# A change to a kernel

A Trainium2 kernel in Tile. Each change is traced through the code before it is run; then its result is given, and at the end why.

## The inputs

The reference program's inputs, by name, type and shape:

~~~text
x: float32 [8, 96, 64, 64]
L0_conv_in_proj_w: float32 [384, 96]
L0_conv_conv_w: float32 [192, 1, 4]
L0_conv_conv_b: float32 [192]
L0_conv_x_proj_w: float32 [38, 192]
L0_conv_dt_proj_w: float32 [192, 6]
L0_conv_dt_proj_b: float32 [192]
L0_conv_A_log: float32 [192, 16]
L0_conv_D: float32 [192]
L0_conv_out_proj_w: float32 [96, 192]
L0_conv_ln_gamma: float32 [96]
L0_conv_ln_beta: float32 [96]
L1_attn_Wqkv: float32 [96, 288]
L1_attn_bqkv: float32 [288]
L1_attn_Wff: float32 [96, 96]
L1_attn_bff: float32 [96]
L1_ffn_W1: float32 [384, 96]
L1_ffn_b1: float32 [384]
L1_ffn_W2: float32 [96, 384]
L1_ffn_b2: float32 [96]
~~~

## The kernel

This version passes the check below.

~~~python
from contextlib import ExitStack
import concourse.bass as bass
import concourse.tile as tile
from concourse import mybir
from concourse.masks import make_identity
from concourse._compat import with_exitstack
F32 = mybir.dt.float32
F32R = mybir.dt.float32r
F16 = mybir.dt.float16
F8 = mybir.dt.float8e5
AF = mybir.ActivationFunctionType
ALU = mybir.AluOpType
C = 96
NS = 16
NJ = 3
NG = 4
NU = NJ * NG * 2
T = 512
NK = T // 128
HID = 384
RANK = 6
POOLED = (2, 3, 10, 11)
POOLED_G = 1
SILU = 10
ROWS_B = (16, 18, 20, 22)
AHEAD = 3
STEPS = {
    0: "F0 F1",
    1: "F0 F1 P",
    2: "F1 | F0 G0",
    3: "E P F1 | F0 G6",
    4: "E F1 | G6",
    5: "E P | F1 W0 G6",
    6: "F0 | E W0 G6",
    7: "F0 P | W0 G6",
    8: "E F0 P | W0 G6",
    9: "E F0 P F1 | W0 G0 G1 G2 G3 G4 G5 G6",
    10: "| P",
    11: "F0 E",
    12: "F0 E | P",
    13: "P E F0",
    14: "P F0 | E F1",
    15: "F1 E F0 P | G5",
    16: "| E F1 F0 W1 P",
    17: "P | F1 W1",
    18: "P P | W1 F1",
    19: "E P | W1",
    20: "E F0 P | W1 F1",
    21: "F1 P | E",
    22: "F1 P E",
    23: "F1 P | E F0",
}
@with_exitstack
def tile_mamba_linear_attention_ffn(
    ctx: ExitStack,
    tc: tile.TileContext,
    x: bass.AP,
    in_proj_w: bass.AP,
    conv_w: bass.AP,
    conv_b: bass.AP,
    x_proj_w: bass.AP,
    dt_proj_w: bass.AP,
    dt_proj_b: bass.AP,
    A_log: bass.AP,
    D: bass.AP,
    out_proj_w: bass.AP,
    ln_gamma: bass.AP,
    ln_beta: bass.AP,
    Wqkv: bass.AP,
    bqkv: bass.AP,
    Wff: bass.AP,
    bff: bass.AP,
    W1: bass.AP,
    b1: bass.AP,
    W2: bass.AP,
    b2: bass.AP,
    out: bass.AP,
):
    nc = tc.nc
    B, _, L = x.shape
    NP = B // 2
    NCH = L // T
    PSUM = bass.MemoryType.PSUM
    const = ctx.enter_context(tc.tile_pool(name="const", bufs=1))
    p1 = ctx.enter_context(tc.tile_pool(name="p1", bufs=1))
    p2 = ctx.enter_context(tc.tile_pool(name="p2", bufs=2))
    dram = ctx.enter_context(tc.tile_pool(name="dram", bufs=2, space=bass.MemoryType.DRAM))
    ps_all = ctx.enter_context(tc.tile_pool(name="ps_all", bufs=1, space=PSUM))
    def view(t, shape):
        n = 1
        for d in shape[1:]:
            n *= d
        t = t.rearrange("p a t -> p (a t)")[0 : shape[0], 0:n]
        if len(shape) == 3:
            t = t.rearrange("p (a b) -> p a b", a=shape[1])
        elif len(shape) == 4:
            t = t.rearrange("p (a b c) -> p a b c", a=shape[1], b=shape[2])
        return t
    def psum(tag="mp"):
        return ps_all.tile([128, T], F32, tag=tag, name=tag, bufs=2 if tag == "cc" else 1)
    ident = const.tile([128, 128], F32, name="ident")
    make_identity(nc, ident)
    mhalf = const.tile([128, 8], F32, name="mhalf")
    nc.vector.memset(mhalf, -0.5)
    def rsqrt(out_, var, eps):
        nc.gpsimd.tensor_scalar_add(out_, var, eps)
        nc.gpsimd.tensor_tensor(
            out_, out_, mhalf[0 : out_.shape[0], 0 : out_.shape[1]], op=ALU.pow
        )
    gn = {}
    def chain_g(p, ahead=1):
        st = p1.tile([C, 2, NCH, 6], F32, tag="gnst", name="gnst")
        def load(c):
            if ahead > 1:
                t = p2.tile([128, 2, T], F32, tag="dbu", name="xg", bufs=AHEAD + 1)[0:C]
            else:
                t = p1.tile([C, 2, T], F32, tag="xg", name="xg")
            nc.sync.dma_start(
                t, x[2 * p : 2 * p + 2, :, c * T : (c + 1) * T].rearrange("b c t -> c b t")
            )
            return t
        loaded = [load(c) for c in range(ahead)]
        yield
        for c in range(NCH):
            t = loaded.pop(0)
            for b in range(2):
                nc.vector.bn_stats(st[:, b, c, :], t[:, b, :])
            if c + ahead < NCH:
                loaded.append(load(c + ahead))
            yield
        mv = p2.tile([C, 2, 2], F32, tag="gnmv", name="gnmv")
        for b in range(2):
            nc.vector.bn_aggr(mv[:, b, :], st[:, b].rearrange("p c s -> p (c s)"))
        mean = p2.tile([C, 2], F32, tag="gnmean", name="gnmean")
        rstd = p2.tile([C, 2], F32, tag="gnrstd", name="gnrstd")
        dev = p2.tile([C, 2], F32, tag="gndev", name="gndev")
        m0 = p2.tile([C, 2], F32, tag="gnm0", name="gnm0")
        nmr = p2.tile([C, 2], F32, tag="gnnmr", name="gnnmr")
        nc.vector.tensor_copy(m0, mv[:, :, 0])
        yield
        ps = psum("mE")
        nc.tensor.matmul(ps[0:C, 0:2], lhsT=groups, rhs=m0, start=True, stop=True)
        yield
        nc.vector.tensor_scalar_mul(mean, ps[0:C, 0:2], 1.0 / 3.0)
        nc.vector.tensor_sub(dev, m0, mean)
        nc.vector.tensor_mul(dev, dev, dev)
        nc.vector.tensor_add(dev, dev, mv[:, :, 1])
        yield
        ps = psum("mE")
        nc.tensor.matmul(ps[0:C, 0:2], lhsT=groups, rhs=dev, start=True, stop=True)
        yield
        nc.vector.tensor_scalar_mul(dev, ps[0:C, 0:2], 1.0 / 3.0)
        rsqrt(rstd, dev, 1e-5)
        yield
        nc.vector.scalar_tensor_tensor(nmr, mean, -1.0, rstd, ALU.mult, ALU.mult)
        gn[p] = (rstd, nmr)
    first_g = chain_g(0, AHEAD + 1)
    next(first_g)
    def blocks(name, size, n, value):
        t = const.tile([C, n, size], F32, name=name)
        nc.vector.memset(t, value)
        nc.gpsimd.affine_select(
            out=t, in_=t, pattern=[[-size, n], [0, size]], compare_op=ALU.is_ge,
            fill=0.0, base=0, channel_multiplier=1,
        )
        nc.gpsimd.affine_select(
            out=t, in_=t, pattern=[[size, n], [0, size]], compare_op=ALU.is_ge,
            fill=0.0, base=size - 1, channel_multiplier=-1,
        )
        return t.rearrange("p n s -> p (n s)")
    groups = blocks("groups", 3, 32, 1.0)
    heads = blocks("heads", 16, 6, 0.25)
    sel = const.tile([128, NG, 2, 128], F32R, name="sel")
    for g in range(NG):
        for b in range(2):
            sn = view(p2.tile([128, 2, T], F32, tag="hs", name="sn", bufs=3), [128, NG, 32])
            for q in range(2):
                rows = slice(64 + 32 * q, 96 + 32 * q)
                nc.vector.memset(sn[rows], 1.0)
                nc.gpsimd.affine_select(
                    out=sn[rows], in_=sn[rows], pattern=[[-1, NG], [0, 32]],
                    compare_op=ALU.is_equal, fill=0.0, base=-(16 * b + 4 * g),
                    channel_multiplier=1,
                )
            nc.vector.tensor_copy(sel[64:128, g, b], sn[64:128].rearrange("p n e -> p (n e)"))
    ssum = const.tile([128, 32], F32, name="ssum")
    for n in range(NG):
        rows = slice(32 * n, 32 * n + 32)
        nc.vector.tensor_copy(ssum[rows], ident[rows, rows])
    gamma = const.tile([128, C], F32, name="gamma")
    nc.sync.dma_start(gamma, ln_gamma.unsqueeze(0).to_broadcast([128, C]))
    idb = const.tile([C + 1, C], F32, name="idb")
    nc.vector.tensor_copy(idb[0:C], ident[0:C, 0:C])
    nc.sync.dma_start(idb[C : C + 1], ln_beta.unsqueeze(0))
    xr = const.tile([C + 1, 2, T], F32, name="xr")
    nc.vector.memset(xr[C : C + 1], 1.0)
    cb = const.tile([128, NJ], F32, name="cb")
    dtb = const.tile([128, NJ], F32, name="dtb")
    dvec = const.tile([128, NJ], F32, name="dvec")
    aneg = const.tile([128, 2 * NJ, NG], F32, name="aneg")
    alog = view(p2.tile([128, 2, T], F32, tag="hs", name="alog", bufs=3), [128, 2 * NJ, NS])
    b1q = const.tile([128, 3], F32, name="b1q")
    b2q = const.tile([C, 1], F32, name="b2q")
    cw = const.tile([C, 2, 4], F32, name="cw")
    with nc.allow_non_contiguous_dma(reason="small per-channel vectors"):
        for h in range(2):
            rows = slice(64 * h, 64 * h + 64)
            nc.scalar.dma_start(cb[rows], conv_b.rearrange("(j p) -> p j", p=64))
            nc.scalar.dma_start(dtb[rows], dt_proj_b.rearrange("(j p) -> p j", p=64))
            nc.scalar.dma_start(dvec[rows], D.rearrange("(j p) -> p j", p=64))
        for n in range(NG):
            nc.scalar.dma_start(
                alog[32 * n : 32 * n + 32], A_log.rearrange("(i e) s -> e i s", e=32)
            )
        nc.scalar.dma_start(b1q, b1.rearrange("(m p) -> p m", p=128))
        nc.scalar.dma_start(b2q, b2.unsqueeze(1))
        nc.scalar.dma_start(cw, conv_w.rearrange("(g p) o k -> p g (o k)", p=C))
    for n in range(NG):
        rows = slice(32 * n, 32 * n + 32)
        nc.scalar.activation(
            aneg[rows], alog[rows].rearrange("e i (g n) -> e i g n", n=NG)[:, :, :, n], AF.Exp
        )
    nc.vector.tensor_scalar_mul(aneg, aneg, -1.0)
    wk = const.tile([C, 4, 2 * C], F32, name="wk")
    wz = const.tile([C, 2 * C], F32, name="wz")
    xpT = const.tile([128, NJ, C], F32, name="xpT")
    dtT = const.tile([2 * RANK, NJ, 128], F32, name="dtT")
    woT = const.tile([128, NJ, 2, C], F32, name="woT")
    nc.vector.memset(woT, 0.0)
    dd = const.tile([128, NJ, 128], F32, name="dd")
    wqkv = const.tile([C + 1, 3 * C], F32, name="wqkv")
    wqT = const.tile([C, C + 1], F32, name="wqT")
    wff = const.tile([C, C], F32, name="wff")
    bffr = const.tile([C + 1, C], F32, name="bffr")
    w1T = const.tile([C, HID], F8, name="w1T")
    w2T = const.tile([128, 3, C], F8, name="w2T")
    nc.sync.dma_start(wqkv[0:C], Wqkv)
    nc.sync.dma_start(wqkv[C : C + 1], bqkv.unsqueeze(0))
    nc.sync.dma_start(wff, Wff)
    nc.sync.dma_start(bffr[C : C + 1], bff.unsqueeze(0))
    def passing(shape, name):
        t = p2.tile([128, 2, T], F32, tag="pr", name=name, bufs=4)
        return view(t, shape)
    wn = passing([C, 4, C], "wn")
    nc.sync.dma_start(wn, in_proj_w.rearrange("(g p) c -> p g c", p=C))
    for k in range(4):
        ps = psum()
        for g in range(2):
            ws = view(p2.tile([128, 2, T], F32, tag="hs", name="ws", bufs=3), [C, C])
            nc.vector.tensor_scalar_mul(ws, wn[:, g, :], cw[:, g, k : k + 1])
            nc.tensor.transpose(ps[0:C, g * C : (g + 1) * C], ws, ident[0:C, 0:C])
        nc.vector.tensor_copy(wk[:, k, :], ps[0:C, 0 : 2 * C])
    ps = psum()
    for g in range(2):
        nc.tensor.transpose(ps[0:C, g * C : (g + 1) * C], wn[:, 2 + g, :], ident[0:C, 0:C])
    nc.vector.tensor_copy(wz, ps[0:C, 0 : 2 * C])
    xn = passing([C, NJ, 128], "xn")
    nc.vector.memset(xn, 0.0)
    dn = passing([128, NJ, 2 * RANK], "dn")
    nc.vector.memset(dn, 0.0)
    xsrc = x_proj_w.rearrange("r (j e) -> r j e", e=64)
    with nc.allow_non_contiguous_dma(reason="small weights"):
        for h in range(2):
            cols = slice(64 * h, 64 * h + 64)
            for to, of, n in ((0, 0, RANK), (32, RANK, NS), (64, RANK + NS, NS)):
                nc.sync.dma_start(
                    xn[to + n * h : to + n * h + n, :, cols], xsrc[of : of + n]
                )
            nc.scalar.dma_start(
                dn[cols, :, RANK * h : RANK * h + RANK],
                dt_proj_w.rearrange("(j p) r -> p j r", p=64),
            )
    for j in range(NJ):
        ps = psum()
        nc.tensor.transpose(ps[:, 0:C], xn[:, j, :], ident[0:C, 0:C])
        nc.tensor.transpose(ps[0 : 2 * RANK, C : C + 128], dn[:, j, :], ident)
        nc.vector.tensor_copy(xpT[:, j, :], ps[:, 0:C])
        nc.vector.tensor_copy(dtT[:, j, :], ps[0 : 2 * RANK, C : C + 128])
        nc.vector.tensor_scalar_mul(dd[:, j, :], ident, dvec[:, j : j + 1])
    on = passing([C, NJ, 2, 64], "on")
    for h in range(2):
        nc.sync.dma_start(on[:, :, h, :], out_proj_w.rearrange("c (j e) -> c j e", e=64))
    ps = psum()
    for j in range(NJ):
        nc.tensor.transpose(
            ps[:, j * C : (j + 1) * C], on[:, j].rearrange("p h e -> p (h e)"),
            ident[0:C, 0:C],
        )
    for h in range(2):
        rows = slice(64 * h, 64 * h + 64)
        nc.vector.tensor_copy(
            woT[rows, :, h, :], ps[rows, 0 : NJ * C].rearrange("p (j c) -> p j c", c=C)
        )
    ps = psum()
    nc.tensor.transpose(ps[0:C, 0 : C + 1], wqkv[:, 0:C], ident[0 : C + 1, 0 : C + 1])
    nc.vector.tensor_copy(wqT, ps[0:C, 0 : C + 1])
    w1n = passing([128, 3, C], "w1n")
    nc.sync.dma_start(w1n, W1.rearrange("(m p) c -> p m c", p=128))
    ps = psum()
    for m in range(3):
        nc.tensor.transpose(ps[0:C, m * 128 : (m + 1) * 128], w1n[:, m, :], ident)
    nc.vector.tensor_copy(w1T, ps[0:C, 0:HID], saturate=False)
    w2n = passing([C, HID], "w2n")
    nc.sync.dma_start(w2n, W2)
    ps = psum()
    for m in range(3):
        nc.tensor.transpose(
            ps[:, m * C : (m + 1) * C], w2n[:, m * 128 : (m + 1) * 128], ident[0:C, 0:C]
        )
    nc.vector.tensor_copy(
        w2T.rearrange("p m c -> p (m c)"), ps[:, 0 : 3 * C], saturate=False
    )
    b8 = p1.tile([128, 4], F8, tag="b8", name="b8")
    nc.vector.tensor_copy(b8[:, 0:3], b1q, saturate=False)
    nc.vector.tensor_copy(b8[0:C, 3:4], b2q, saturate=False)
    nc.vector.tensor_copy(b1q, b8[:, 0:3])
    nc.vector.tensor_copy(b2q, b8[0:C, 3:4])
    t1e = const.tile([128, 2 * NK, C + 1], F32, name="t1e")
    nc.vector.memset(t1e[:, :, C : C + 1], 1.0)
    waiting = {}
    def later(kind, work):
        if kind in waiting:
            waiting[kind].append(work)
        else:
            work()
    def now(kind):
        for work in waiting[kind]:
            work()
        waiting[kind].clear()
    def norm_stats(src, n, tag):
        mv = p2.tile([128, n, 2], F32, tag=f"mv{tag}", name="mv")
        rstd = p2.tile([128, n], F32, tag=f"rs{tag}", name="rs")
        nmr = p2.tile([128, n], F32, tag=f"nm{tag}", name="nm")
        st = p2.tile([128, n, 6], F32, tag=f"st{tag}", name="st")
        for i in range(n):
            nc.vector.bn_stats(st[:, i, :], src[:, i, :])
        for i in range(n):
            nc.vector.bn_aggr(mv[:, i, :], st[:, i, :])
        def ends():
            nc.gpsimd.tensor_scalar_mul(nmr, mv[:, :, 0], -1.0)
            rsqrt(rstd, mv[:, :, 1], 1e-5)
            nc.gpsimd.tensor_mul(nmr, nmr, rstd)
        later("norms", ends)
        return rstd, nmr
    def normalise(dst, src, norm, q):
        nc.scalar.activation(
            dst, src, AF.Identity, bias=norm[1][:, q : q + 1], scale=norm[0][:, q : q + 1]
        )
    x_next = {}
    def load_x(p, c):
        t = p1.tile([C, 2, T + 3], F32, tag="x", name="x")
        h = 3 if c else 0
        if not c:
            nc.gpsimd.memset(t[:, :, 0:3], 0.0)
        nc.sync.dma_start(
            t[:, :, 3 - h : T + 3],
            x[2 * p : 2 * p + 2, :, c * T - h : (c + 1) * T].rearrange("b c t -> c b t"),
        )
        x_next[p, c] = t
    def chain_p(p, c, s, after):
        rstd, nmr = gn[p]
        xt = x_next.pop((p, c))
        u = p1.tile([C, 2, T + 3], F32, tag="u", name="u")
        for b in range(2):
            nc.scalar.activation(
                u[:, b, :], xt[:, b, :], AF.Identity,
                bias=nmr[:, b : b + 1], scale=rstd[:, b : b + 1],
            )
            if c == 0:
                nc.gpsimd.memset(u[:, b, 0:3], 0.0)
            if not b:
                yield
        if after:
            load_x(*after)
        yield
        def conv(j, ps, part):
            for k in range(2 * part, 2 * part + 2):
                for b in range(2):
                    nc.tensor.matmul(
                        ps[64 * b : 64 * b + 64, :], lhsT=wk[:, k, 64 * j : 64 * j + 64],
                        rhs=u[:, b, k : k + T], start=(k == 0), stop=(k == 3),
                    )
        def proj_z(j):
            ps = psum()
            for b in range(2):
                nc.tensor.matmul(
                    ps[64 * b : 64 * b + 64, :], lhsT=wz[:, 64 * j : 64 * j + 64],
                    rhs=u[:, b, 3 : T + 3], start=True, stop=True,
                )
            return ps
        xm = zs = None
        for j in range(NJ):
            if j:
                nc.scalar.activation(xm[:, j - 1, :], ps, AF.Identity, bias=cb[:, j - 1 : j])
            ps = psum()
            conv(j, ps, 0)
            yield
            conv(j, ps, 1)
            yield
            if not j:
                xm = s["xm"] = p2.tile([128, NJ, T], F32, tag="xm", name="xm")
        nc.scalar.activation(xm[:, NJ - 1, :], ps, AF.Identity, bias=cb[:, NJ - 1 : NJ])
        zs = s["zs"] = p2.tile([128, NJ, T], F32, tag="zs", name="zs")
        for j in range(NJ):
            ps = proj_z(j)
            yield
            nc.scalar.copy(zs[:, j, :], ps)
        yield
        nc.scalar.activation(xm, xm, AF.Silu)
        nc.scalar.activation(zs, zs, AF.Silu)
        yield
        dbl = p1.tile([C, T], F32, tag="dbl", name="dbl")
        ps = psum()
        for j in range(NJ):
            nc.tensor.matmul(
                ps[0:C, :], lhsT=xpT[:, j, :], rhs=xm[:, j, :],
                start=(j == 0), stop=(j == NJ - 1),
            )
        yield
        nc.scalar.copy(dbl, ps[0:C, :])
        cs = s["cs"] = p2.tile([128, T], F32R, tag="cs", name="cs")
        nc.scalar.copy(cs[64:96], ps[64:96, :])
        later(
            "others",
            lambda: nc.gpsimd.tensor_sub(cs[96:128], dbl[64:96], cs[64:96].bitcast(F32)),
        )
        bd = s["bd"] = dram.tile([4 * NS, T], F32, tag="bd", name="bd")
        nc.sync.dma_start(bd, dbl[32:96, :])
        delta = p1.tile([128, NJ, T], F32, tag="delta", name="delta")
        for j in range(NJ):
            ps = psum()
            nc.tensor.matmul(
                ps, lhsT=dtT[:, j, :], rhs=dbl[0 : 2 * RANK, :], start=True, stop=True
            )
            yield
            nc.scalar.activation(delta[:, j, :], ps, AF.Identity, bias=dtb[:, j : j + 1])
        nc.scalar.activation(delta, delta, AF.Softplus)
        yield
        for part in ((0,), (1, 2)):
            for j in part:
                ld = s["ld", j] = dram.tile([128, T], F32, tag=f"ld{j}", name="ld")
                nc.sync.dma_start(ld, delta[:, j, :])
            def inputs(part=part):
                for j in part:
                    du = p2.tile([128, T], F32, tag="du1", name="du")
                    nc.gpsimd.tensor_mul(du, delta[:, j, :], xm[:, j, :])
                    lu = s["lu", j] = dram.tile([128, T], F32, tag=f"lu{j}", name="lu")
                    nc.sync.dma_start(lu, du)
            later("others", inputs)
            if part == (0,):
                yield
    def spread(s, j):
        for to, of in (("du", "lu"), ("dl", "ld")):
            t = s[to, j] = p2.tile([128, 4, T], F32, tag=to, name=to)
            for n in range(NG):
                nc.sync.dma_start(
                    t[32 * n : 32 * n + 32],
                    s[of, j].rearrange("(q e) t -> e q t", e=32),
                )
    def rows(s, to, of, g):
        t = s[to, g] = p2.tile([128, 2, T], F32, tag=to, name=to, bufs=NG if to == "b" else 1)
        for n in range(NG):
            nc.sync.dma_start(
                t[32 * n : 32 * n + 32],
                s["bd"][of : of + 2 * NS].rearrange("(b n) t -> n b t", b=2)[NG * g + n]
                .unsqueeze(0)
                .to_broadcast([32, 2, T]),
            )
    def rows_b(s, g):
        rows(s, "b", 0, g)
    def where(u):
        return u // (2 * NG), (u // 2) % NG, u % 2
    def products_b(s, u):
        j, g, b = where(u)
        dbu = s["dbu", u] = p2.tile([128, 2, T], F32, tag="dbu", name="dbu", bufs=AHEAD + 1)
        nc.gpsimd.tensor_mul(
            dbu, s["du", j][:, 2 * b : 2 * b + 2, :],
            s["b", g][:, b, :].unsqueeze(1).to_broadcast([128, 2, T]),
        )
    def rows_c(s, u):
        j, g, b = where(u)
        if u in POOLED:
            return
        cc = s["cc", u] = ps_all.tile([128, T], F32, tag="cc", name="cc", bufs=2)
        nc.tensor.matmul(
            cc, lhsT=sel[64:128, g, b], rhs=s["cs"][64:128, :], start=True, stop=True
        )
    def decay(s, u, h, bank=None):
        if ("da", u, h) in s:
            return
        j, g, b = where(u)
        da = psum(bank) if bank else ps_all.tile([128, T], F32, tag="da", name="da", bufs=2)
        s["da", u, h] = da
        nc.scalar.activation(
            da, s["dl", j][:, 2 * b + h, :], AF.Exp, scale=aneg[:, 2 * j + h, g : g + 1]
        )
    state = {}
    def sums(s, u):
        j, g, _ = where(u)
        for b in range(2):
            pr = s.pop(("pr", u - 1 + b))
            for h in range(2):
                q = 64 * b + 32 * h
                nc.tensor.matmul(
                    s["y"][q : q + 32, :], lhsT=ssum, rhs=pr[:, h, :],
                    start=False, stop=(g == NG - 1),
                )
    def skip(s, j):
        s["y"] = ps_all.tile([128, T], F32, tag="y", name="y", bufs=1)
        nc.tensor.matmul(
            s["y"], lhsT=dd[:, j, :], rhs=s["xm"][:, j, :], start=True, stop=False
        )
    def gate(s, j):
        zs = s["zs"][:, j, :]
        nc.vector.tensor_mul(zs, s["y"], zs)
    def unit(s, prev, nxt, first, u, steps):
        def at(v):
            return (s, v) if v < NU else (nxt, v - NU)
        if u - 1 in POOLED:
            pooled(s, u - 1)
        if u:
            nc.scalar.copy(state["new"][:, u - 1, :], s.pop(("hs", u - 1))[:, :, T - 1])
        else:
            if prev is not None:
                nc.scalar.copy(state["new"][:, NU - 1, :], prev.pop(("hs", NU - 1))[:, :, T - 1])
            state["last"] = state.get("new")
            state["new"] = p2.tile([128, NU, 2], F32, tag="state", name="state")
        to, v = at(u + 1)
        if to is not None:
            rows_c(to, v)
        if u % 2 == 0 and (u or prev is not None) and (u - 1) not in POOLED:
            sums(s if u else prev, (u or NU) - 1)
        now("norms")
        steps(u, 0)
        to, v = at(u + AHEAD)
        if to is not None:
            products_b(to, v)
        hs = s["hs", u] = p2.tile([128, 2, T], F32, tag="hs", name="hs", bufs=3)
        dbu = s.pop(("dbu", u))
        to, v = at(u + 1)
        for h in range(2):
            nc.vector.tensor_tensor_scan(
                hs[:, h, :], s.pop(("da", u, h)), dbu[:, h, :],
                0.0 if first else state["last"][:, u, h : h + 1], ALU.mult, ALU.add,
            )
            if to is not None:
                decay(to, v, h)
        now("others")
        new = u % (2 * NG) == 1
        if new and u > 1:
            gate(s, u // (2 * NG) - 1)
        elif new and prev is not None:
            gate(prev, NJ - 1)
        if u == SILU and (nxt is not None):
            for h in range(2):
                decay(s, u + 2, h, ("mp", "mE")[h])
        steps(u, 1)
        if u - 4 in POOLED and u % 2:
            sums(s, u - 4)
        if new:
            skip(s, u // (2 * NG))
        if u in POOLED:
            return
        pr = s["pr", u] = p2.tile([128, 2, T], F32, tag="pr", name="pr", bufs=4)
        nc.vector.tensor_mul(
            pr, hs, s.pop(("cc", u)).unsqueeze(1).to_broadcast([128, 2, T])
        )
    def pooled(s, u):
        j, g, b = where(u)
        pr = s["pr", u] = p2.tile([128, 2, T], F32, tag="pq", name="pr")
        nc.gpsimd.tensor_mul(
            pr, s["hs", u], s["c", g][:, b, :].unsqueeze(1).to_broadcast([128, 2, T])
        )
    gram = {}
    kept = {}
    def chain_e(p, c, s):
        zs = s["zs"]
        o = t1e[:, :, 0:C]
        def half(t, b):
            return t[:, b * NK : (b + 1) * NK, :]
        def project(part):
            ps = psum("mE")
            for k in range(2):
                tok = (2 * part + k) * 128
                for j in range(NJ):
                    nc.tensor.matmul(
                        ps[:, 2 * k * C : 2 * (k + 1) * C], lhsT=zs[:, j, tok : tok + 128],
                        rhs=woT[:, j].rearrange("p b c -> p (b c)"),
                        start=(j == 0), stop=(j == NJ - 1),
                    )
            return ps
        def projected(part, ps):
            nc.scalar.copy(
                o.rearrange("p (b k) c -> p k b c", b=2)[:, 2 * part : 2 * part + 2],
                ps[:, 0 : NK * C].rearrange("p (k b c) -> p k b c", k=2, b=2),
            )
        def tokens(b):
            ps = psum("mE")
            for k in range(NK):
                nc.tensor.matmul(
                    ps[:, k * C : (k + 1) * C], lhsT=xr[:, b, k * 128 : (k + 1) * 128], rhs=idb,
                    start=True, stop=True,
                )
            return ps[:, 0 : NK * C].rearrange("p (k c) -> p k c", c=C)
        def scale(dst, src, norm, part):
            for i in range(2 * part, 2 * part + 2):
                normalise(dst[:, i, :], src[:, i, :], norm, i)
        def gains(b):
            nc.gpsimd.tensor_mul(
                half(o, b), half(o, b), gamma.unsqueeze(1).to_broadcast([128, NK, C])
            )
        nc.sync.dma_start(
            xr[0:C], x[2 * p : 2 * p + 2, :, c * T : (c + 1) * T].rearrange("b c t -> c b t")
        )
        ps = project(0)
        yield
        projected(0, ps)
        ps = project(1)
        yield
        projected(1, ps)
        yield
        norm = norm_stats(o, 2 * NK, "o")
        yield
        for part in range(4):
            scale(o, o, norm, part)
            yield
        gains(0)
        ps = tokens(0)
        yield
        x1 = p1.tile([128, 2 * NK, C], F32, tag="x1", name="x1")
        nc.vector.tensor_add(half(x1, 0), ps, half(o, 0))
        yield
        gains(1)
        ps = tokens(1)
        yield
        nc.vector.tensor_add(half(x1, 1), ps, half(o, 1))
        norm = norm_stats(x1, 2 * NK, "x")
        yield
        x1d = dram.tile([128, 2 * NK, C], F32, tag="x1d", name="x1d", bufs=NCH + 4)
        nc.sync.dma_start(x1d, x1)
        scale(o, x1, norm, 0)
        scale(o, x1, norm, 1)
        yield
        def products(b):
            ps = psum("mE")
            for k in range(NK):
                t = t1e[:, b * NK + k, :]
                nc.tensor.matmul(
                    ps[0 : C + 1, 0 : C + 1], lhsT=t, rhs=t, start=(k == 0), stop=(k == NK - 1)
                )
            return ps[0 : C + 1, 0 : C + 1]
        def collect(b, ps):
            if c == 0:
                nc.vector.tensor_copy(gram[p][:, b, :], ps)
            else:
                nc.vector.tensor_add(gram[p][:, b, :], ps, gram[p][:, b, :])
        if c == 0:
            gram[p] = p2.tile([C + 1, 2, C + 1], F32, tag="gram", name="gram")
        scale(o, x1, norm, 2)
        ps = products(0)
        yield
        collect(0, ps)
        scale(o, x1, norm, 3)
        yield
        ps = products(1)
        t1d = dram.tile([128, 2 * NK, C + 1], F32, tag="t1d", name="t1d", bufs=NCH + 4)
        nc.sync.dma_start(t1d, t1e)
        kept[p, c] = (x1d, t1d)
        yield
        collect(1, ps)
    attn_w = {}
    def chain_w(p, b, bank):
        if p not in attn_w:
            attn_w[p] = p2.tile([C + 1, 2, C], F32, tag="attw", name="attw")
        w = attn_w[p]
        ps = psum(bank)
        nc.tensor.matmul(
            ps[0 : C + 1, 0:C], lhsT=gram[p][:, b, :], rhs=wqkv[:, C : 2 * C],
            start=True, stop=True,
        )
        yield
        gk = p1.tile([C + 1, C], F32, tag="gk", name="gk")
        nc.vector.tensor_copy(gk, ps[0 : C + 1, 0:C])
        ps = psum(bank)
        nc.tensor.matmul(
            ps[0:C, 0:C], lhsT=wqkv[:, 2 * C : 3 * C], rhs=gk, start=True, stop=True
        )
        yield
        kv = p1.tile([C, C], F32, tag="kv", name="kv")
        nc.vector.tensor_mul(kv, ps[0:C, 0:C], heads)
        ps = psum(bank)
        nc.tensor.matmul(ps[0:C, 0:C], lhsT=kv, rhs=wff, start=True, stop=True)
        yield
        kf = p1.tile([C + 1, C], F32, tag="gk", name="kf")[0:C]
        nc.vector.tensor_copy(kf, ps[0:C, 0:C])
        ps = psum(bank)
        nc.tensor.matmul(ps[0 : C + 1, 0:C], lhsT=wqT, rhs=kf, start=True, stop=True)
        yield
        nc.vector.tensor_copy(w[0:C, b, :], ps[0:C, 0:C])
        nc.vector.tensor_add(w[C : C + 1, b, :], ps[C : C + 1, 0:C], bffr[C : C + 1, :])
    def chain_f(p, c, b, banks, of_t1=None, of_x2=None):
        bank = banks[0]
        x1d, t1d = kept[p, c]
        blk = slice(b * NK, (b + 1) * NK)
        bufs = 4 if of_t1 else 1
        x2 = p2.tile([128, NK, C], F32, tag=of_x2 or f"x2{b}", name="x2", bufs=bufs)
        tp = p2.tile([128, NK, C + 1], F32, tag=of_t1 or "tp", name="tp", bufs=bufs)
        nc.sync.dma_start(tp, t1d[:, blk, :])
        nc.sync.dma_start(x2, x1d[:, blk, :])
        yield
        ps = psum(bank)
        for k in range(NK):
            nc.tensor.transpose(ps[0 : C + 1, k * 128 : (k + 1) * 128], tp[:, k, :], ident)
        yield
        tT = p2.tile([C + 1, T], F32, tag="rows", name="tT")
        nc.scalar.copy(tT, ps[0 : C + 1, :])
        yield
        ps = psum(bank)
        for k in range(NK):
            nc.tensor.matmul(
                ps[:, k * C : (k + 1) * C], lhsT=tT[:, k * 128 : (k + 1) * 128],
                rhs=attn_w[p][:, b, :], start=True, stop=True,
            )
        yield
        x2f = x2.rearrange("p k c -> p (k c)")
        nc.vector.tensor_add(x2f, ps[:, 0 : NK * C], x2f)
        norm = norm_stats(x2, NK, f"f{b}")
        yield
        bank = banks[1]
        o2 = p1.tile([128, NK, C], F32, tag="o2", name="o2")
        for k in range(NK):
            normalise(o2[:, k, :], x2[:, k, :], norm, k)
        yield
        ps = psum(bank)
        for k in range(NK):
            nc.tensor.transpose(ps[0:C, k * 128 : (k + 1) * 128], o2[:, k, :], ident)
        yield
        qT = p1.tile([C, T], F8, tag="qT", name="qT")
        nc.scalar.activation(qT, ps[0:C, :], AF.Copy, saturate=False)
        yield
        h8 = []
        h16 = []
        def hidden(m):
            ps = psum(bank)
            nc.tensor.matmul(
                ps, lhsT=w1T[:, m * 128 : (m + 1) * 128], rhs=qT, start=True, stop=True
            )
            return ps
        def rounded(m, ps):
            h16.append(p2.tile([128, T], F16, tag="h16", name="h16"))
            nc.scalar.copy(h16[m], ps)
        def relu(m):
            if not m:
                h8.append(p1.tile([128, 3, T], F8, tag="h8", name="h8"))
            if of_t1:
                nc.vector.tensor_scalar(
                    h16[m], h16[m], b1q[:, m : m + 1], 0.0, ALU.add, ALU.max
                )
            else:
                nc.scalar.activation(h16[m], h16[m], AF.Relu, bias=b1q[:, m : m + 1])
            later(
                "others",
                lambda: nc.gpsimd.tensor_copy(h8[0][:, m, :], h16[m], saturate=False),
            )
        ps = hidden(0)
        yield
        rounded(0, ps)
        ps = hidden(1)
        yield
        rounded(1, ps)
        relu(0)
        ps = hidden(2)
        yield
        rounded(2, ps)
        relu(1)
        yield
        relu(2)
        yield
        ps = psum(bank)
        for m in range(3):
            nc.tensor.matmul(
                ps[0:C, :], lhsT=w2T[:, m, :], rhs=h8[0][:, m, :], start=(m == 0), stop=(m == 2)
            )
        yield
        y16 = p1.tile([C, T], F16, tag="y16", name="y16")
        nc.scalar.copy(y16, ps[0:C, :])
        if of_t1:
            nc.vector.tensor_scalar(y16, y16, b2q, None, ALU.add)
        else:
            nc.scalar.activation(y16, y16, AF.Identity, bias=b2q)
        ps = psum(bank)
        for k in range(NK):
            nc.tensor.transpose(ps[0:C, k * 128 : (k + 1) * 128], x2[:, k, :], ident)
        yield
        res = p2.tile([C, T], F32, tag="rows", name="res")
        nc.vector.tensor_add(res, ps[0:C, :], y16)
        nc.sync.dma_start(out[2 * p + b, :, c * T : (c + 1) * T], res)
    chunks = [(p, c) for p in range(NP) for c in range(NCH)]
    slots = [{} for _ in chunks]
    N = len(chunks)
    LAG = NCH + 1
    load_x(0, 0)
    for _ in first_g:
        pass
    for _ in chain_p(0, 0, slots[0], chunks[1]):
        pass
    for g in range(NG):
        rows_b(slots[0], g)
    rows(slots[0], "c", 2 * NS, POOLED_G)
    spread(slots[0], 0)
    running = {}
    running["P"] = chain_p(*chunks[1], slots[1], chunks[2])
    for _ in range(6):
        next(running["P"])
    def step(name, i, u):
        p, c = chunks[i]
        if name[0] == "W" and c != 1 or name[0] == "G" and c != int(name[1]):
            return
        if name[0] == "G":
            name = "G"
        if name not in running:
            gen = None
            if name == "P" and u == 18 and i + 2 < N:
                after = chunks[i + 3] if i + 3 < N else None
                gen = chain_p(*chunks[i + 2], slots[i + 2], after)
            elif name == "E" and u == 3 and i:
                gen = chain_e(*chunks[i - 1], slots[i - 1])
            elif name == "F0" and u == 20 and i >= LAG:
                gen = chain_f(*chunks[i - LAG], 1, ("mE", "mF"))
            elif name == "F1" and u == 9 and i >= LAG:
                gen = chain_f(*chunks[i - LAG], 0, ("mE", "mF"))
            elif name == "W0" and u == 5 and p:
                gen = chain_w(p - 1, 0, "mE")
            elif name == "W1" and u == 16 and p:
                gen = chain_w(p - 1, 1, "mF")
            elif name == "G" and c == 0 and u == 2 and p + 1 < NP:
                gen = chain_g(p + 1)
            if gen is None:
                return
            running[name] = gen
        if next(running[name], "end") == "end":
            del running[name]
    def run_out(gens, lag=0):
        waiting, gens, turn = list(gens), [], 0
        while waiting or gens:
            while waiting and turn >= 0:
                gens.append(waiting.pop(0))
                turn -= lag
            gens = [g for g in gens if next(g, "end") != "end"]
            turn += 1
    waiting.update(norms=[], others=[])
    with tc.manual_schedule():
        for u in range(AHEAD):
            products_b(slots[0], u)
        for h in range(2):
            decay(slots[0], 0, h)
        rows_c(slots[0], 0)
        for i, (p, c) in enumerate(chunks):
            s = slots[i]
            prev = slots[i - 1] if i else None
            nxt = slots[i + 1] if i + 1 < N else None
            def steps(u, part):
                if part == 0:
                    if u in (0, 2 * NG):
                        spread(s, 1 + u // (2 * NG))
                    if nxt is not None and u == 18:
                        spread(nxt, 0)
                    if nxt is not None and u in ROWS_B:
                        rows_b(nxt, ROWS_B.index(u))
                    if nxt is not None and u == 17:
                        rows(nxt, "c", 2 * NS, POOLED_G)
                for name in (STEPS[u] + "|").split("|")[part].split():
                    step(name, i, u)
            for u in range(NU):
                unit(s, prev, nxt, c == 0, u, steps)
    for kind in list(waiting):
        now(kind)
        del waiting[kind]
    s = slots[N - 1]
    sums(s, NU - 1)
    gate(s, NJ - 1)
    rest = [(p, c, b) for p in range(NP) for c in range(NCH) for b in range(2)]
    rest = rest[2 * (N - LAG) :]
    banks = ("mE", "mF", "cc", "y")
    def tail_f(p):
        return [
            chain_f(*r, (banks[i % 4],) * 2, "dbu", "pr")
            for i, r in enumerate(r for r in rest if r[0] == p)
        ]
    run_out([*running.values(), chain_e(*chunks[N - 1], s)])
    run_out(tail_f(NP - 2), 4)
    run_out([chain_w(NP - 1, b, banks[b]) for b in range(2)])
    run_out(tail_f(NP - 1), 4)
_INS = [
    "x",
    "L0_conv_in_proj_w",
    "L0_conv_conv_w",
    "L0_conv_conv_b",
    "L0_conv_x_proj_w",
    "L0_conv_dt_proj_w",
    "L0_conv_dt_proj_b",
    "L0_conv_A_log",
    "L0_conv_D",
    "L0_conv_out_proj_w",
    "L0_conv_ln_gamma",
    "L0_conv_ln_beta",
    "L1_attn_Wqkv",
    "L1_attn_bqkv",
    "L1_attn_Wff",
    "L1_attn_bff",
    "L1_ffn_W1",
    "L1_ffn_b1",
    "L1_ffn_W2",
    "L1_ffn_b2",
]
def kernel(**inputs):
    import numpy as _np
    import concourse.bacc as _bacc
    import concourse.tile as _tile
    from concourse import mybir as _mybir
    from concourse.bass_utils import run_bass_kernel_spmd as _run
    nc = _bacc.Bacc("TRN2", target_bir_lowering=False, num_devices=1)
    shape = inputs["x"].shape
    flat = (shape[0], shape[1], shape[2] * shape[3])
    arrays, args = {}, []
    for name in _INS:
        a = _np.ascontiguousarray(inputs[name])
        if name == "x":
            a = a.reshape(flat)
        arrays[f"in_{name}_dram"] = a
        args.append(
            nc.dram_tensor(
                f"in_{name}_dram", a.shape, _mybir.dt.from_np(a.dtype), kind="ExternalInput"
            ).ap()
        )
    args.append(nc.dram_tensor("out_0_dram", flat, _mybir.dt.float32, kind="ExternalOutput").ap())
    with _tile.TileContext(nc) as tc:
        tile_mamba_linear_attention_ffn(tc, *args)
    r = _run(nc, [arrays], core_ids=[0])
    return r.results[0]["out_0_dram"].reshape(shape)
~~~

## The check

Each version is built for the chip and then run in the instruction-level simulator with its race detector on. The run must end, and the outputs must be finite and agree with the reference within bounds. A version can fail by a data race, a semaphore race, a deadlock, NaN or inf, wrong values, a read of memory that it has not written, or a refusal by the build. The simulator fills memory that was never written with NaN and refuses most reads of bytes that still belong to an earlier tile. Tile gives a tile its slot at its first write; tiles of one tag take their slots in the order in which the code first writes them, while other ready work may be reordered; a deadlock over slots is found when the kernel is built.

## Change 1, to the kernel above

~~~diff
--- before.py
+++ after.py
@@ -25,8 +25,8 @@
 ROWS_B = (16, 18, 20, 22)
 AHEAD = 3
 STEPS = {
-    0: "F0 F1",
-    1: "F0 F1 P",
+    0: "E F1",
+    1: "E F0 F1 P",
     2: "F1 | F0 G0",
     3: "E P F1 | F0 G6",
     4: "E F1 | G6",
@@ -39,8 +39,8 @@
     11: "F0 E",
     12: "F0 E | P",
     13: "P E F0",
-    14: "P F0 | E F1",
-    15: "F1 E F0 P | G5",
+    14: "P F0 | E",
+    15: "E F0 P | G5",
     16: "| E F1 F0 W1 P",
     17: "P | F1 W1",
     18: "P P | W1 F1",
@@ -48,7 +48,7 @@
     20: "E F0 P | W1 F1",
     21: "F1 P | E",
     22: "F1 P E",
-    23: "F1 P | E F0",
+    23: "F1 P | E",
 }
 @with_exitstack
 def tile_mamba_linear_attention_ffn(
@@ -97,7 +97,7 @@
             t = t.rearrange("p (a b c) -> p a b c", a=shape[1], b=shape[2])
         return t
     def psum(tag="mp"):
-        return ps_all.tile([128, T], F32, tag=tag, name=tag, bufs=2 if tag == "cc" else 1)
+        return ps_all.tile([128, T], F32, tag=tag, name=tag, bufs=2 if tag in ("cc", "da") else 1)
     ident = const.tile([128, 128], F32, name="ident")
     make_identity(nc, ident)
     mhalf = const.tile([128, 8], F32, name="mhalf")
@@ -331,7 +331,7 @@
         mv = p2.tile([128, n, 2], F32, tag=f"mv{tag}", name="mv")
         rstd = p2.tile([128, n], F32, tag=f"rs{tag}", name="rs")
         nmr = p2.tile([128, n], F32, tag=f"nm{tag}", name="nm")
-        st = p2.tile([128, n, 6], F32, tag=f"st{tag}", name="st")
+        st = p1.tile([128, n, 6], F32, tag=f"st{tag}", name="st")
         for i in range(n):
             nc.vector.bn_stats(st[:, i, :], src[:, i, :])
         for i in range(n):
@@ -654,6 +654,18 @@
                 nc.vector.tensor_copy(gram[p][:, b, :], ps)
             else:
                 nc.vector.tensor_add(gram[p][:, b, :], ps, gram[p][:, b, :])
+        t1d = dram.tile([C + 1, 2, T], F32, tag="t1d", name="t1d", bufs=NCH + 4)
+        def transposed(b):
+            ps = psum("mE")
+            for k in range(NK):
+                nc.tensor.transpose(
+                    ps[0 : C + 1, k * 128 : (k + 1) * 128], t1e[:, b * NK + k, :], ident
+                )
+            return ps
+        def stored(b, ps):
+            tT = p2.tile([C + 1, T], F32, tag="rows", name="tT")
+            nc.scalar.copy(tT, ps[0 : C + 1, :])
+            nc.sync.dma_start(t1d[:, b, :], tT)
         if c == 0:
             gram[p] = p2.tile([C + 1, 2, C + 1], F32, tag="gram", name="gram")
         scale(o, x1, norm, 2)
@@ -663,11 +675,15 @@
         scale(o, x1, norm, 3)
         yield
         ps = products(1)
-        t1d = dram.tile([128, 2 * NK, C + 1], F32, tag="t1d", name="t1d", bufs=NCH + 4)
-        nc.sync.dma_start(t1d, t1e)
+        yield
+        collect(1, ps)
+        ps = transposed(0)
+        yield
+        stored(0, ps)
+        ps = transposed(1)
+        yield
+        stored(1, ps)
         kept[p, c] = (x1d, t1d)
-        yield
-        collect(1, ps)
     attn_w = {}
     def chain_w(p, b, bank):
         if p not in attn_w:
@@ -698,22 +714,19 @@
         yield
         nc.vector.tensor_copy(w[0:C, b, :], ps[0:C, 0:C])
         nc.vector.tensor_add(w[C : C + 1, b, :], ps[C : C + 1, 0:C], bffr[C : C + 1, :])
-    def chain_f(p, c, b, banks, of_t1=None, of_x2=None):
+    def chain_f(p, c, b, banks, lane=None):
         bank = banks[0]
         x1d, t1d = kept[p, c]
+        after = lane is not None
+        def place(tag, out_tag, bufs):
+            return dict(tag=out_tag, bufs=bufs) if after else dict(tag=tag, bufs=1)
         blk = slice(b * NK, (b + 1) * NK)
-        bufs = 4 if of_t1 else 1
-        x2 = p2.tile([128, NK, C], F32, tag=of_x2 or f"x2{b}", name="x2", bufs=bufs)
-        tp = p2.tile([128, NK, C + 1], F32, tag=of_t1 or "tp", name="tp", bufs=bufs)
-        nc.sync.dma_start(tp, t1d[:, blk, :])
+        x2 = p2.tile(
+            [128, NK, C], F32, name="x2", **place(f"x2{b}", ("pr", "b")[(lane or 0) % 2], 4)
+        )
+        tT = p2.tile([C + 1, T], F32, name="tT", **place("tp", "dbu", AHEAD + 1))
+        nc.sync.dma_start(tT, t1d[:, b, :])
         nc.sync.dma_start(x2, x1d[:, blk, :])
-        yield
-        ps = psum(bank)
-        for k in range(NK):
-            nc.tensor.transpose(ps[0 : C + 1, k * 128 : (k + 1) * 128], tp[:, k, :], ident)
-        yield
-        tT = p2.tile([C + 1, T], F32, tag="rows", name="tT")
-        nc.scalar.copy(tT, ps[0 : C + 1, :])
         yield
         ps = psum(bank)
         for k in range(NK):
@@ -727,7 +740,7 @@
         norm = norm_stats(x2, NK, f"f{b}")
         yield
         bank = banks[1]
-        o2 = p1.tile([128, NK, C], F32, tag="o2", name="o2")
+        o2 = p2.tile([128, NK, C], F32, name="o2", **place("o2", "hs", 3))
         for k in range(NK):
             normalise(o2[:, k, :], x2[:, k, :], norm, k)
         yield
@@ -735,7 +748,7 @@
         for k in range(NK):
             nc.tensor.transpose(ps[0:C, k * 128 : (k + 1) * 128], o2[:, k, :], ident)
         yield
-        qT = p1.tile([C, T], F8, tag="qT", name="qT")
+        qT = p2.tile([C, T], F8, name="qT", **place("qT", "zs", 2))
         nc.scalar.activation(qT, ps[0:C, :], AF.Copy, saturate=False)
         yield
         h8 = []
@@ -747,12 +760,13 @@
             )
             return ps
         def rounded(m, ps):
-            h16.append(p2.tile([128, T], F16, tag="h16", name="h16"))
+            to = dict(tag=("du", "dl")[lane % 2] if after else "h16")
+            h16.append(p2.tile([128, T], F16, name="h16", **to))
             nc.scalar.copy(h16[m], ps)
         def relu(m):
             if not m:
-                h8.append(p1.tile([128, 3, T], F8, tag="h8", name="h8"))
-            if of_t1:
+                h8.append(p2.tile([128, 3, T], F8, name="h8", **place("h8", "xm", 2)))
+            if after:
                 nc.vector.tensor_scalar(
                     h16[m], h16[m], b1q[:, m : m + 1], 0.0, ALU.add, ALU.max
                 )
@@ -782,9 +796,9 @@
                 ps[0:C, :], lhsT=w2T[:, m, :], rhs=h8[0][:, m, :], start=(m == 0), stop=(m == 2)
             )
         yield
-        y16 = p1.tile([C, T], F16, tag="y16", name="y16")
+        y16 = p2.tile([C, T], F16, name="y16", **place("y16", "pq", 2))
         nc.scalar.copy(y16, ps[0:C, :])
-        if of_t1:
+        if after:
             nc.vector.tensor_scalar(y16, y16, b2q, None, ALU.add)
         else:
             nc.scalar.activation(y16, y16, AF.Identity, bias=b2q)
@@ -881,16 +895,20 @@
     gate(s, NJ - 1)
     rest = [(p, c, b) for p in range(NP) for c in range(NCH) for b in range(2)]
     rest = rest[2 * (N - LAG) :]
-    banks = ("mE", "mF", "cc", "y")
-    def tail_f(p):
+    def tail_f(p, banks):
         return [
-            chain_f(*r, (banks[i % 4],) * 2, "dbu", "pr")
+            chain_f(*r, (banks[i % len(banks)],) * 2, i)
             for i, r in enumerate(r for r in rest if r[0] == p)
         ]
-    run_out([*running.values(), chain_e(*chunks[N - 1], s)])
-    run_out(tail_f(NP - 2), 4)
-    run_out([chain_w(NP - 1, b, banks[b]) for b in range(2)])
-    run_out(tail_f(NP - 1), 4)
+    def ends():
+        yield from chain_e(*chunks[N - 1], s)
+        yield
+        ws = [chain_w(NP - 1, b, ("mE", "mp")[b]) for b in range(2)]
+        while ws:
+            ws = [w for w in ws if next(w, "end") != "end"]
+            yield
+    run_out([ends(), *running.values(), *tail_f(NP - 2, ("cc", "y"))])
+    run_out(tail_f(NP - 1, ("mE", "mF", "cc", "y", "mp", "da")), 3)
 _INS = [
     "x",
     "L0_conv_in_proj_w",
~~~

### Trace

1. Hunks in order.
- `STEPS` 0/1 gain `E`; step 0 loses `F0`; 14/15 lose `F1`; 23 loses `F0`.
- `psum`: tag `da` gets `bufs=2`.
- `norm_stats`: `st` moves from `p2` to `p1`.
- `chain_e`: `t1d` becomes DRAM `[97, 2, 512]`; new `transposed` (reads `t1e`, writes PSUM `mE`) and `stored` (tag `rows`, DMA to `t1d`); two more yields.
- `chain_f`: loads `tT` directly (tag `tp`); the `mE` transpose and copy go; tail tiles borrow tags `pr`, `b`, `dbu`, `hs`, `zs`, `du`, `dl`, `xm`, `pq`.
- Tail: `ends()` chains the last `chain_e` and `chain_w`, and stands first in `run_out`, ahead of `*running.values()`.

2. Do the call counts fit `STEPS`? `chain_e` had 16 yields, so 17 calls; it now has 18 yields, 19 calls. `E` appears at u = 3, 4, 5, 6, 8, 9, 11, 12, 13, 14, 15, 16, 19, 20, 21, 22, 23 (17 calls), then 0 and 1 of the next chunk: 19. `chain_f` drops from 16 calls to 14. `F0`: 20, 1, 2, 3, 6, 7, 8, 9, 11, 12, 13, 14, 15, 16, which is 14. `F1`: 9, 16, 17, 18, 20, 21, 22, 23, 0, 1, 2, 3, 4, 5, also 14. Each generator ends before the unit that restarts it. In chunks 0 and 1, `E` at u = 0, 1 meets `gen is None` and returns.

3. The single `mE` slot in a middle chunk: is each tile's reader written before the next tile's writer?
- u=13 `tokens(0)`, read u=14. u=15 `tokens(1)`, read u=16 by `E`.
- u=16, `"| E F1 ..."`: `F1` call 2 writes after that read; its `tensor_add(x2f, ...)` comes at u=17.
- u=20 `products(0)`, collected u=21. u=22 `products(1)`, collected u=23.
- u=23 `transposed(0)`; u=0 `stored(0)`, `transposed(1)`; u=1 `stored(1)`.
- u=1, `"E F0 F1 P"`: `F0` call 2 writes after `stored(1)`; read u=2. u=3 `project(0)`.
The chain alternates write and read throughout. `transposed(1)` reads `t1e` at u=0 and the next `projected(0)` overwrites it at u=4, by which point that `mE` tile has long been read.

4. Other main-loop tags. `tp` (one slot): `F1` loads at u=9 and reads at 16; `F0` loads at 20 and reads at 1. `rows` (two slots): `stored` at 0 and 1, `res` at 5 and 16, each drained by its own DMA. `st` is written by `bn_stats` and read by `bn_aggr` inside one call, so one slot suffices. Deferred norms: `F0` statistics at u=2, `now("norms")` at the top of u=3, `normalise` in part 1 of u=3; `F1` likewise at 17 and 18. `kept[p, c]` of chunk i is set at u=1 of chunk i+2, and read at chunk i+`LAG`. `collect(1)` stays at u=23, ahead of `W0` at u=5.

5. Legality and space. The transposes write `ps[0:97, k*128:(k+1)*128]`, 512 fp32 columns, one bank, from SBUF `[128, 97]`. ScalarE reads PSUM into SBUF, and the DMA leaves from SBUF. Both halves `t1d[:, b, :]` are written by `stored` before any load. PSUM: `mp`, `mE`, `mF`, `y`, two `cc`, two `da`, 8 banks. `bufs` on borrowed tags match their first uses: `pr` 4, `b` 4, `dbu` 4, `hs` 3, `zs`, `xm`, `pq`, `du`, `dl` 2. SBUF: `tp` grows from 1552 to 2048 bytes, while `st` gives back 192 + 192 + 96 + 96 = 576. There is no net growth.

6. What is still running when the main loop ends? In chunk N-1, `E` was started at u=3 for chunk N-2 and has had 17 calls. Call 17 ended on `ps = transposed(0)`; call this tile T0. Two calls remain, and no u = 0, 1 follows. Previously this generator was deleted at u=23. `running` now holds, in insertion order, the old `E`, `F1` (8 calls done, using `mF` only from here) and `F0` (1 call done).

7. `run_out([ends(), *running.values(), ...])` with `lag=0` starts all generators at once. Program order:
- Turn 1, `ends()`: `ps = project(0)`, `mE` tile P0.
- Turn 1, old `E`: `stored(0, ps)` reads T0; `transposed(1)` writes `mE` tile T1, reading `t1e[:, 4:8, :]`.
- Turn 1, `F0`: attention matmuls, `mE` tile A.
- Turn 2, `ends()`: `projected(0, ps)` reads P0 and writes `o.rearrange("p (b k) c -> p k b c", b=2)[:, 0:2]`, which is `t1e` blocks 0, 1, 4, 5.
First writes of tag `mE` keep code order: T0, P0, T1, A. P0 behind T0 is harmless: `stored(0)` needs only T0 and a `rows` slot, and ready work may be reordered ahead of P0.

8. Can T1 get the slot? `mE` has `bufs=1`.
- T1 needs P0 released.
- P0 is released after its reader, the `nc.scalar.copy` in `projected(0, ps)`.
- That copy overwrites `t1e[:, 4:6, 0:96]`, which `transposed(1)` reads earlier in program order for k = 0, 1. Tile orders the write after those reads.
- Those reads are the transposes whose output is T1; the k = 0 transpose is T1's first write.
So T1 waits on P0's release, the release on the copy, and the copy on T1's transposes. Reordering cannot open this, since T1 cannot be first written ahead of P0. The cycle holds on every schedule.

9. Remaining tail places. `tail_f(NP - 2, ("cc", "y"))` covers chunk N-`LAG`, whose `kept` entry and `attn_w` exist. `chain_w(NP - 1, ...)` follows the last `collect` through `yield from`. `tail_f(NP - 1, ...)` is built only after the first `run_out` returns, when `kept` holds chunks N-2 and N-1. Borrowed `zs` is needed by the NP-2 lanes while one slot is still read by `project`; the other slot, chunk N-2's, is free. The last `run_out` with `lag=3` shares two-slot tags such as `zs`, `xm` and `pq` among several lanes; a further slot cycle there is possible, but it lies later and would be the same kind of failure.

10. Weighing. The main loop is consistent in call counts, `mE` order, first writes and space, and step 5 found no illegal operand. The certain fault is step 8: with `ends()` placed first, the last `chain_e` takes the only `mE` slot ahead of the unfinished previous `chain_e`, and its evacuation depends on that chain's `transposed(1)`. A deadlock over slots is found when the kernel is built, so no race or value fault can be met first. The forecast is a deadlock reported at build.

Verdict before the run: it deadlocks (chance of passing: 5 in 100).

### Result

The version deadlocked.

~~~text
DeadlockException: Deadlock detected!
Tile x2_25610 (needed by I-25613, InstDMACopy from kernel.py::729) is waiting for a slot of tag 'b' of pool 'p2' (bufs=4); all of that tag's slots are held by x2_24820, x2_25230, x2_25325, x2_25466.
Tile mE_24799 (needed by I-24800, InstMatmult from kernel.py::661) is waiting for a slot of tag 'mE' (without tag= or offset=, a tile's tag is its name) of pool 'ps_all' (bufs=1); all of that tag's slots are held by mE_24789.
Tile tT_25395 (needed by I-25396, InstDMACopy from kernel.py::728) is waiting for a slot of tag 'dbu' of pool 'p2' (bufs=4); all of that tag's slots are held by tT_25200, tT_25231, tT_25271, tT_25326.
Tile x2_25682 (needed by I-25685, InstDMACopy from kernel.py::729) is waiting for a slot of tag 'pr' of pool 'p2' (bufs=4); all of that tag's slots are held by x2_25199, x2_25270, x2_25394, x2_25538.
If the tiles on a line above must be live at the same time, raise bufs= for their tag or give some of them another tag.
  line 955, in kernel: with _tile.TileContext(nc) as tc:
~~~

## Trying a fix

Step 8 found this cycle: mE_24799 is its T1 at line 661, held off by mE_24789, its P0. The waits on 'b', 'dbu' and 'pr' likely only queue behind it. The repair tried here is to advance the older `chain_e` before `ends()`, keeping their overlap.

~~~diff
--- before.py
+++ after.py
@@ -908,5 +908,5 @@
             ws = [w for w in ws if next(w, "end") != "end"]
             yield
-    run_out([ends(), *running.values(), *tail_f(NP - 2, ("cc", "y"))])
+    run_out([*running.values(), ends(), *tail_f(NP - 2, ("cc", "y"))])
     run_out(tail_f(NP - 1, ("mE", "mF", "cc", "y", "mp", "da")), 3)
 _INS = [
~~~

T1 is now first written before P0, `stored(1)` precedes `projected(0)`, and `F0` takes its `mE` tile between them with an independent reader. No count or space total changes. In the last `run_out`, lanes three turns apart finish each `zs`, `xm` and `pq` tile before its slot is needed again. The remaining risk is a race or value fault that the failed build hid. Chance of passing: 88 in 100.

The patched version passed the check.

The run confirms the forecast: with `*running.values()` ahead of `ends()`, the build finds no slot cycle and the simulator no race or wrong value; it was not run on a chip. The patch cures the fault and keeps the change and its overlap. It only puts P0 behind T1 and `F0`'s tile on `mE`. By reading, another bank for the last `chain_e` would also do.

## Why change 1 failed

Tiles of one tag are first written in code order, so a tile waits for the last reader of the tile before it on a one-slot tag. If that reader overwrites what the waiting tile's writer still has to read, no reordering opens the cycle. The order comes from the list given to `run_out`. In the kernel before the change, the earlier `chain_e` ended at u=23, so none of it was left over.

On a chip. The build stops while the instructions are being ordered, so no program exists and nothing reaches a chip.

The trace in hindsight. Steps 6 to 8 decided it: the two leftover calls, the order T0, P0, T1 on `mE`, and the `t1e` overlap at blocks 4 and 5. Step 3 called the `mE` chain alternating without listing `W0`, `chain_g` and the `SILU` decay; the patched version keeps that main loop, which clears them for the build. Step 9's possible second cycle in the `lag=3` `run_out` is also settled for the build: that line is unchanged in the patched version.

To carry over. When a stepped generator gains yields that spill into the next loop trip, count what is left unfinished at loop exit and write out the tail's program order. For each tag it shares with a newly started chain, one-slot tags first, check that the last use that must free the slot does not itself wait on the waiting tile's writer. Here that use overwrites a buffer which the writer, earlier in program order, still has to read; any other dependency on that writer would close the cycle too.
